# A change to a kernel

A Trainium2 kernel in Tile for eight cores. Each change is traced through the code before it is run; then its result is given, and at the end why.

## The inputs

From the reference program:

~~~python
kernel_name = 'mk_prb_d2_jaxref_r8_2739e7'
~~~

The reference program's inputs, by name, type and shape, before any split over the cores:

~~~text
L0_attn_hidden_states: bfloat16 [4, 512, 256]
L0_attn_w_qkv: bfloat16 [768, 256]
L0_attn_b_qkv: bfloat16 [768]
L0_attn_w_out: bfloat16 [256, 256]
L0_attn_b_out: bfloat16 [256]
L0_ffn_gate_weight: bfloat16 [16, 256]
L0_ffn_w_gate: bfloat16 [16, 256, 176]
L0_ffn_w_up: bfloat16 [16, 256, 176]
L0_ffn_w_down: bfloat16 [16, 176, 256]
L0_ffn_ws_gate: bfloat16 [256, 352]
L0_ffn_ws_up: bfloat16 [256, 352]
L0_ffn_ws_down: bfloat16 [352, 256]
L1_attn_w_qkv: bfloat16 [384, 256]
L1_attn_b_qkv: bfloat16 [384]
L1_attn_w_out: bfloat16 [256, 256]
L1_attn_b_out: bfloat16 [256]
L1_ffn_W1: bfloat16 [7, 256, 256]
L1_ffn_Wg: bfloat16 [7, 256, 256]
L1_ffn_W2: bfloat16 [7, 256, 256]
L1_ffn_Ws1: bfloat16 [256, 256]
L1_ffn_Wsg: bfloat16 [256, 256]
L1_ffn_Ws2: bfloat16 [256, 256]
L1_ffn_gate_w: bfloat16 [256, 7]
L1_ffn_gate_b: bfloat16 [7]
L1_ffn_biases: bfloat16 [7]
~~~

## The kernel

This version passes the check below. Parts that the changes do not touch are left out, as marked.

~~~python
from contextlib import ExitStack
import concourse.bass as bass
from concourse import mybir
from concourse.libnrt import (
    PhysicalAddress,
    get_dma_mask_from_physical,
    logical_to_physical_core_id,
)
# ... lines 9 to 14 stand in the diff
AX = mybir.AxisListType
# ... lines 16 to 22 stand in the diff
    phys = logical_to_physical_core_id(arm.logical - arm.logical % 8 + rank)
    pa = PhysicalAddress.from_phys(phys)
    return pa, get_dma_mask_from_physical(arm.pa.phys, phys)
def kernel(tc, ins, outs):
    with ExitStack() as es:
        _build(tc, ins, outs, es)
def _build(tc, ins, outs, es):
    nc = tc.nc
    cst = es.enter_context(tc.sbuf_pool(name="cst", bufs=1))
    wk = es.enter_context(tc.sbuf_pool(name="wk", bufs=2))
    ps = es.enter_context(tc.psum_pool(name="ps", bufs=1))
    es.enter_context(tc.manual_schedule(engines={ET.PE, ET.DVE, ET.Activation}))
    def st(shape, dt, name):
        return cst.tile(shape, dt, name=name, tag=name)
    def psum_t(shape, dt=F32):
        return ps.tile(shape, dt, name="pt", tag="t", bufs=1)
    def psum_m(shape, dt=F32):
        return ps.tile(shape, dt, name="pm", tag="m", bufs=1)
    def psum_b(shape, dt=F32):
        return ps.tile(shape, dt, name="pb", tag="accb", bufs=1)
    def psum_s(shape, dt=F32):
        return ps.tile(shape, dt, name="pss", tag="s", bufs=2)
    mm = nc.tensor.matmul
    peer = st([128, 2, 2, 128], F16, "peer")
    gat = st([128, 7, 2, 256], BF16, "gat")
    cc = es.enter_context(tc.collective(replica_groups=GROUPS, shared_outs=[peer[:], gat[:]], sems=3))
    recv0, recv1, rv = cc.sems
    dr = es.enter_context(tc.tile_pool(name="dr", bufs=1, space=bass.MemoryType.DRAM))
    V, S, G, T = nc.vector, nc.scalar, nc.gpsimd, nc.tensor
# ... lines 52 to 54 left out
    for i, off in ((0, half * 256), (1, 256 - half * 256)):
        nc.sync.dma_start(
            out=xa[:, 2 * i : 2 * i + 2, :],
            in_=x_in[0, bass.ds(off, 256), :].rearrange("(t p) h -> p t h", p=128),
        )
    wq0 = st([128, 6, 256], BF16, "wq0")
    S.dma_start(out=wq0[:], in_=ins["L0_attn_w_qkv"].rearrange("(c p) h -> p c h", p=128))
    b0row = st([128, 128], BF16, "b0row")
    V.memset(b0row[:], 0.0)
    S.dma_start(out=b0row[0:6, :], in_=ins["L0_attn_b_qkv"].rearrange("(c p) -> c p", p=128))
# ... lines 65 to 67 left out
    nc.sync.dma_start(out=wsg[:], in_=ins["L0_ffn_ws_gate"].rearrange("(k p) f -> p k f", p=128))
    nc.sync.dma_start(out=wsu[:], in_=ins["L0_ffn_ws_up"].rearrange("(k p) f -> p k f", p=128))
    gw0 = st([16, 256], BF16, "gw0")
    nc.sync.dma_start(out=gw0[:], in_=ins["L0_ffn_gate_weight"][:, :])
    wo0 = st([128, 2, 256], BF16, "wo0")
# ... lines 73 to 80 stand in the diff
    cb = (0, 4, 11, 16, 22)
    for i in range(4):
        e0, e1 = eb[i : i + 2]
        for dst, name in ((wg, "L0_ffn_w_gate"), (wu, "L0_ffn_w_up")):
            for k in range(2):
                nc.sync.dma_start(
                    out=dst[:, k, e0:e1, :],
# ... lines 88 to 99 left out
    w1o = st([128, 2, 256], BF16, "w1o")
    nc.sync.dma_start(out=w1o[:], in_=ins["L1_attn_w_out"].rearrange("(c p) h -> p c h", p=128))
# ... lines 102 to 122 left out
    for dst, name in ((W1, "L1_ffn_Ws1"), (Wg, "L1_ffn_Wsg"), (W2, "L1_ffn_Ws2")):
        nc.sync.dma_start(out=dst[:, 7, :, :], in_=ins[name].rearrange("(k p) f -> p k f", p=128))
    for dst, name in ((W1, "L1_ffn_W1"), (Wg, "L1_ffn_Wg"), (W2, "L1_ffn_W2")):
        nc.sync.dma_start(out=dst[:, 0:7, :, :], in_=ins[name].rearrange("e (k p) f -> p e k f", p=128))
    nc.sync.dma_start(out=bo1[:], in_=ins["L1_attn_b_out"][:].partition_broadcast(128))
    id32 = st([128, 128], F32, "id32")
    id16 = st([128, 128], F16, "id16")
    idb = st([128, 128], BF16, "idb")
    idm = st([128, 128], BF16, "idm")
    for t, v in ((id16, 1.0), (idb, 1.0), (id32, 1.0), (idm, 1.0 / 64)):
        G.memset(t[:], 0.0)
# ... lines 134 to 141 stand in the diff
    Wz1 = st([128, 2, 128], BF16, "Wz1")
    V.memset(Wz1[:], 0.0)
    sel = st([128, 2816], F16, "sel")
    for lo, hi in ((0, 768), (768, 1792), (1792, 2816)):
        v = sel[:, lo:hi]
        G.memset(v, 1.0)
        G.affine_select(
            out=v, in_=v, compare_op=ALU.is_ge, fill=0.0, base=lo, pattern=[[1, hi - lo]], channel_multiplier=-176
        )
        G.affine_select(
            out=v, in_=v, compare_op=ALU.is_ge, fill=0.0, base=175 - lo, pattern=[[-1, hi - lo]],
# ... lines 153 to 157 left out
    bd = st([128, 4, 32], BF16, "bd")
    bdsel = st([128, 4, 32], BF16, "bdsel")
    G.memset(bdsel[:], 0.0)
    for r in range(4):
        G.memset(bdsel[32 * r : 32 * r + 1, r, :], 1.0)
    offc = st([128, 1], F32, "offc")
    mpad = [st([128, 4, 128], BF16, f"mpad{i}") for i in range(2)]
    for t in mpad:
        G.memset(t[:], 0.0)
    wqp = st([128, 2, 8, 128], BF16, "wqp")
# ... lines 168 to 179 stand in the diff
    xn32 = st([128, 2, 256], F32, "xn32")
    xnT = st([128, 2, 512], F16, "xnT")
    xnT32 = st([128, 2, 256], F32, "xnT32")
    A = st([128, 2, 256], F16, "A")
    woT = st([128, 2, 256], BF16, "woT")
    M0 = st([128, 2, 256], F16, "M0")
# ... lines 186 to 189 left out
    tmpT = st([128, 2, 256], F16, "tmpT")
    xr = st([128, 2, 256], F32, "xr")
    stt = [st([128, 2, 6], F32, f"stt{i}") for i in range(2)]
    mv = [st([128, 2, 2], F32, f"mv{i}") for i in range(2)]
    rs = [st([128, 2], F32, f"rs{i}") for i in range(2)]
    nmr = st([128, 2], F32, "nmr")
    pa = psum_m([128, 2, 256])
    for h1 in range(2):
        for o in range(2):
            mm(pa[:, h1, :], wq0[:, o, 128 * h1 : 128 * h1 + 128], wq0[:, 2 + o, :], start=o == 0, stop=o == 1)
    pb0 = psum_b([128, 6])
    mm(pb0[:], b0row[:], idb[:, 0:6], start=True, stop=True)
    bn(xa, 0, stt[0], 0)
# ... lines 203 to 213 stand in the diff
    V.tensor_copy(b0c[:], pb0[:])
    for t in range(2):
        S.activation(xn32[:, t, :], xa[:, t, :], ACTF.Identity, bias=nmr[:, t : t + 1], scale=rs[0][:, t : t + 1])
# ... lines 217 to 223 stand in the diff
        for t in range(2):
            for k in range(2):
                T.transpose(pt[:, k, t, :], xn[:, 2 * hv + t, 128 * k : 128 * k + 128], id16[:])
        V.tensor_copy(xnT[:, :, 256 * hv : 256 * hv + 256], pt[:].rearrange("p k t c -> p k (t c)"))
    def transpose2(dst, src, psum, cp):
        pt = psum([128, 2, 2, 128], BF16)
        for oc in range(2):
            for k in range(2):
                T.transpose(pt[:, k, oc, :], src[:, oc, 128 * k : 128 * k + 128], idb[:])
        cp(dst[:], pt[:].rearrange("p k o c -> p k (o c)"))
    x_transposes(0)
    pkb = psum_b([128, 2])
    for h2 in range(2):
        for o in range(2):
            mm(pkb[:, h2 : h2 + 1], wq0[:, 2 + o, 128 * h2 : 128 * h2 + 128], b0c[:, o : o + 1], start=o == 0, stop=o == 1)
    V.tensor_scalar(kb[:], pkb[:], 1.0 / 16, None, ALU.mult)
    ptm = psum_m([128, 2, 256])
# ... lines 241 to 247 stand in the diff
        V.tensor_scalar(tmpT[:, h2, :], ptm[:, h2, :], 1.0 / 16, kb[:, h2 : h2 + 1], ALU.mult, ALU.add)
    x_transposes(1)
    def gate_w():
        pt = psum_t([128, 2, 128])
        for qt in range(2):
            mm(pt[:, qt, :], Wz[:, qt, :], id16[:], start=True, stop=True)
        V.tensor_copy(WT0[:], pt[:].rearrange("p q c -> p (q c)"))
    def m0_mm():
        pm_ = psum_t([128, 2, 256])
        for h1 in range(2):
            for o in range(2):
                mm(pm_[:, h1, :], wq0[:, 4 + o, 128 * h1 : 128 * h1 + 128], woT[:, o, :], start=o == 0, stop=o == 1)
        S.copy(M0[:], pm_[:])
    def rb_mm():
        pb = psum_t([128, 256])
        for o in range(2):
            mm(pb[:], b0c[:, 4 + o : 5 + o].to_broadcast([128, 128]), woT[:, o, :], start=o == 0, stop=o == 1)
        V.tensor_tensor(rb0[:], pb[:], bo0[:], ALU.add)
        for t in range(2):
            G.tensor_tensor(xr[:, t, :], xa[:, t, :], rb0[:], ALU.add)
    PT0 = st([128, 4, 256], F16, "PT0")
    ctxT0 = st([128, 2, 256], F16, "ctxT0")
    def pt_trans(qt):
        pt = psum_t([128, 4, 128], F16)
        for kt in range(4):
            T.transpose(pt[:, kt, :], P0[:, qt, 128 * kt : 128 * kt + 128], id16[:])
        S.copy(PT0[:, :, 128 * qt : 128 * qt + 128], pt[:])
    def ctx_mm():
        pt = psum_t([128, 2, 256])
        for h in range(2):
            for kt in range(4):
                mm(pt[:, h, :], xn[:, kt, 128 * h : 128 * h + 128], PT0[:, kt, :], start=kt == 0, stop=kt == 3)
        S.copy(ctxT0[:], pt[:])
    def up_mm(s, wgate, wup, cols, rhs, tok):
        for which, w in ((0, wgate), (1, wup)):
# ... lines 283 to 290 stand in the diff
    def acc_of(qt):
        if acc0[qt] is None:
            acc0[qt] = ps.tile([128, 256], F32, name=f"acc0{qt}", tag=("acc", "accb")[qt], bufs=1)
        return acc0[qt]
    def att_out():
        for qt in range(2):
            for h in range(2):
                mm(acc_of(qt)[:], ctxT0[:, h, 128 * qt : 128 * qt + 128], M0[:, h, :],
                   start=not st0[qt], stop=False, skip_group_check=True)
                st0[qt] = True
    def up0(i):
        s = psum_s([128, 2, 2, 256])
# ... lines 303 to 305 left out
        else:
            c = 256 * (i - 2)
            cols = [(c, 128), (c + 128, 128)]
            wa, wb_ = (lambda k, c, n: wgf[:, k, c : c + n]), (lambda k, c, n: wuf[:, k, c : c + n])
        up_mm(s, wa, wb_, cols, lambda k: xnT[:, k, 0:256], slice(0, 256))
        n, nn = cols[0][1], len(cols)
        if i < 2:
            sl = wk.tile([128, 2, 256], F32, name="sl2", tag="e1th", bufs=2)
            S.activation(sl[0:n, 0:nn, :], s[0:n, 0, 0:nn, :], ACTF.Tanh, scale=0.5)
        else:
            sl = wk.tile([128, 2, 256], F16, name="sl", tag="e0sl", bufs=3)
            S.activation(sl[0:n, 0:nn, :], s[0:n, 0, 0:nn, :], ACTF.Silu)
        pairs[i] = (s, sl, n, nn)
    def t0(i):
        s, sl, n, nn = pairs[i]
        t = wk.tile([128, 2, 256], F16, name="tt", tag="e0tt", bufs=5)
        if i < 2:
            w = wk.tile([128, 2, 256], F32, name="w2", tag="e1w", bufs=2)
            V.scalar_tensor_tensor(
                w[0:n, 0:nn, :], sl[0:n, 0:nn, :], 1.0, s[0:n, 0, 0:nn, :], ALU.add, ALU.mult
            )
            sl = w
        V.tensor_tensor(t[0:n, 0:nn, :], s[0:n, 1, 0:nn, :], sl[0:n, 0:nn, :], ALU.mult)
        pairs[i] = t
    def wb0(i):
        wb = psum_m([128, 2, 256])
        for ci in range(2):
            c = 256 * (i - 2) + 128 * ci
            mm(wb[:, ci, :], sel[:, c : c + 128], WT0[:], start=True, stop=True)
        a = wk.tile([128, 2, 256], F16, name="aa", tag="e0aa", bufs=11)
        V.tensor_tensor(a[:], wb[:], pairs[i][:], ALU.mult)
        pairs[i] = a
    def down0(i, qt, last=False):
        if i == 0:
            ch = [(wsd[:, 0, :], 128), (wsd[:, 1, :], 128)]
        elif i == 1:
# ... lines 342 to 344 left out
        for ci, (w, n) in enumerate(ch):
            mm(acc_of(qt)[:], pairs[i][0:n, ci, 128 * qt : 128 * qt + 128], w,
               start=not st0[qt], stop=last and ci == len(ch) - 1, skip_group_check=True)
            st0[qt] = True
# ... lines 349 to 355 stand in the diff
        for k in range(2):
            for oc in range(3):
                T.transpose(pt[:, k, oc, :], w1q[:, oc, 128 * k : 128 * k + 128], idb[:])
        for k in range(2):
            for a in range(2):
                S.copy(
# ... lines 362 to 364 left out
            S.copy(
                wkp[:, k, :, :].rearrange("p a (r e) -> p a r e", r=4)[:, :, :, 0:8],
                pt[:, k, 2, 0:64].rearrange("p (a r d) -> p a r d", a=2, r=4),
            )
        S.copy(wv1[:], pt[:, :, 2, 64:128])
    def prep_b():
        pt = psum_t([128, 10])
        mm(pt[:], brow[:].rearrange("p r e -> p (r e)"), idb[:, 0:10], start=True, stop=True)
        V.tensor_copy(bq1[:], pt[:, 0:8])
        V.scalar_tensor_tensor(bk1[:], col8[:].to_broadcast([128, 2]), 64.0, pt[:, 8:10], ALU.mult, ALU.add)
        V.tensor_copy(gw1f[:], gw1[:])
        V.tensor_scalar(offc[:], col8[:], -OFF * 8.0 ** 0.5 / 64, None, ALU.mult)
        G.tensor_scalar(W2[:, 7, :, :], W2[:, 7, :, :], 0.5, None, ALU.mult)
    def prep_bd():
        pt = psum_t([128, 128])
        mm(pt[:], ones8[:], bdsel[:].rearrange("p r e -> p (r e)"), start=True, stop=True)
        V.tensor_copy(bd[:].rearrange("p r e -> p (r e)"), pt[:])
# ... lines 382 to 384 left out
    pg = psum_t([128, 2, 16], BF16)
    for k in range(2):
        T.transpose(pg[:, k, :], gw0[:, 128 * k : 128 * k + 128], idb[0:16, 0:16])
    V.tensor_copy(gT0[:], pg[:])
    p32 = psum_m([128, 2, 2, 128], F32)
    for t in range(2):
        for k in range(2):
            T.transpose(p32[:, k, t, :], xn32[:, t, 128 * k : 128 * k + 128], id32[:])
    S.copy(xnT32[:], p32[:].rearrange("p k t c -> p k (t c)"))
    P0 = st([128, 2, 512], F16, "P0")
    nm0 = st([128, 2], F32, "nm0")
    sm0 = st([128, 2], F32, "sm0")
    psc = [psum_b([128, 512]), psum_t([128, 512])]
    for qt in range(2):
# ... lines 399 to 401 left out
    for qt in range(2):
        V.tensor_reduce(nm0[:, qt : qt + 1], psc[qt][:], AX.X, ALU.max, negate=True)
        S.activation(P0[:, qt, :], psc[qt][:], ACTF.Exp, bias=nm0[:, qt : qt + 1], accum_out=sm0[:, qt : qt + 1])
    plg = psum_m([128, 2, 16])
    for qt in range(2):
        for k in range(2):
            mm(plg[:, qt, :], xnT32[:, k, 128 * qt : 128 * qt + 128], gT0[:, k, :], start=k == 0, stop=k == 1)
# ... lines 409 to 414 left out
    WT0 = st([128, 256], F16, "WT0")
    V.tensor_copy(lg0[:], plg[:])
    for qt in range(2):
        V.max(mx0[:, qt, :], lg0[:, qt, :])
    V.tensor_scalar(ng0[:], mx0[:, :, 0], -1.0, None, ALU.mult)
    for qt in range(2):
        S.activation(ex0[:, qt, :], lg0[:, qt, :], ACTF.Exp, bias=ng0[:, qt : qt + 1], accum_out=sg0[:, qt : qt + 1])
    S.preload_act_table(ACTF.Silu)
    V.reciprocal(sm0[:], sm0[:])
    for qt in range(2):
        V.tensor_scalar(P0[:, qt, :], P0[:, qt, :], sm0[:, qt : qt + 1], None, ALU.mult)
    V.reciprocal(sg0[:], sg0[:])
    for qt in range(2):
        V.scalar_tensor_tensor(Wt0[:, qt, :], lg0[:, qt, :], mx0[:, qt, 3:4], ex0[:, qt, :], ALU.is_ge, ALU.mult)
        V.tensor_scalar(Wz[:, qt, 0:16], Wt0[:, qt, :], sg0[:, qt : qt + 1], None, ALU.mult)
    NP = 13
    HOLD = 6
    def prep_sd():
        G.tensor_scalar(wsd[:, 0:2, :], wsd[:, 0:2, :], 0.5, None, ALU.mult)
        G.tensor_scalar(wsd[0:96, 2, :], wsd[0:96, 2, :], 0.5, None, ALU.mult)
    prep_sd()
    extra = {
        2: [lambda: transpose2(woT, wo0, psum_b, S.copy)],
        3: [gate_w],
        4: [lambda: pt_trans(0)],
        5: [lambda: pt_trans(1)],
        6: [m0_mm],
        7: [ctx_mm],
# ... lines 443 to 449 stand in the diff
        for f in extra.get(i, []):
            f()
        if i - 1 >= 3:
            wb0(i - 1)
# ... lines 454 to 472 left out
    down0(NP - 1, 0, last=True)
    x1 = st([128, 2, 256], F32, "x1")
    y32 = st([128, 2, 256], F32, "y32")
    yT32 = st([128, 2, 2, 128], F32, "yT32")
    yT = st([128, 2, 2, 128], F16, "yT")
# ... lines 478 to 499 stand in the diff
            cc.remote_dma(dst, yT[:, t, :, :], remote_sem=sem, pid=pa_.pnc, routing_id=pa_.rid, dma_engine_mask=mask)
    def q_proj(t, a, psum, eng):
        pq = psum([128, 4, 128])
        for j in range(4):
            for k in range(2):
                mm(pq[:, j, :], wqp[:, k, 4 * a + j, :], yT[:, t, k, :], start=k == 0, stop=k == 1)
        dst = qT[:, a, :, 128 * t : 128 * t + 128]
        if eng is V:
            V.tensor_tensor(dst, pq[:], bq1[:, 4 * a : 4 * a + 4].unsqueeze(2).to_broadcast([128, 4, 128]), ALU.add)
# ... lines 509 to 556 stand in the diff
    s1 = st([128, 2], F32, "s1")
    pr1 = st([128, 2, 7], F32, "pr1")
    bp1 = st([128, 2, 8], F32, "bp1")
    mx1 = st([128, 2, 8], F32, "mx1")
    w1s = st([128, 2], F32, "w1s")
    Wt1 = st([128, 2, 7], F32, "Wt1")
    G.memset(bp1[:], -1.0e30)
    def gate1_a(psum):
        plg = psum([128, 2, 8])
        for qt in range(2):
            for k in range(2):
                mm(plg[:, qt, 0:7], yT32[:, qt, k, :], gw1f[:, k, :], start=k == 0, stop=k == 1)
        V.tensor_tensor(lg1[:], plg[:, :, 0:7], gb1[:].unsqueeze(1).to_broadcast([128, 2, 7]), ALU.add)
        V.tensor_reduce(ng1[:], lg1[:], AX.X, ALU.max, negate=True)
        for qt in range(2):
            S.activation(ex1[:, qt, :], lg1[:, qt, :], ACTF.Exp, bias=ng1[:, qt : qt + 1], accum_out=s1[:, qt : qt + 1])
    def gate1_b():
        V.reciprocal(s1[:], s1[:])
        for qt in range(2):
            V.tensor_scalar(pr1[:, qt, :], ex1[:, qt, :], s1[:, qt : qt + 1], None, ALU.mult)
        V.tensor_tensor(bp1[:, :, 0:7], pr1[:], bs1[:].unsqueeze(1).to_broadcast([128, 2, 7]), ALU.add)
        for qt in range(2):
            V.max(mx1[:, qt, :], bp1[:, qt, :])
            V.scalar_tensor_tensor(
                Wt1[:, qt, :], bp1[:, qt, 0:7], mx1[:, qt, 2:3], pr1[:, qt, :], ALU.is_ge, ALU.mult,
                accum_out=w1s[:, qt : qt + 1],
            )
        V.reciprocal(w1s[:], w1s[:])
        for qt in range(2):
# ... lines 586 to 592 stand in the diff
            tt1[e] = wk.tile([128, 2, 256], BF16, name="tt1", tag="e0aa", bufs=11)
        return tt1[e]
    ups = {}
    WT1 = st([8, 256], BF16, "WT1")
    WB1 = st([128, 7, 256], BF16, "WB1")
    def up1_mm(e, toks):
        if e not in ups:
            ups[e] = psum_s([128, 2, 2, 256])
        for t in toks:
            up_mm(
                ups[e], lambda k, c, n: W1[:, e, k, c : c + n], lambda k, c, n: Wg[:, e, k, c : c + n],
                [(0, 128), (128, 128)], (lambda k: yT[:, :, k, :]) if t is None else (lambda k: yT[:, t, k, :]),
                slice(0, 256) if t is None else slice(128 * t, 128 * t + 128),
            )
    def act1(e):
        s = ups[e]
        th = wk.tile([128, 2, 256], F32, name="th", tag="e1th", bufs=2)
        w = wk.tile([128, 2, 256], F32, name="w", tag="e1w", bufs=2)
# ... lines 611 to 626 stand in the diff
            mm(pt[:, qt, :], Wz1[:, qt, :], idb[:], start=True, stop=True)
        V.tensor_copy(WT1[:], pt[0:8, :, :].rearrange("p q c -> p (q c)"))
        wdr = dr.tile([8, 256], BF16, name="wdr")
        nc.sync.dma_start(out=wdr[:], in_=WT1[:])
        nc.sync.dma_start(
            out=WB1[:].rearrange("p e t -> p (e t)"),
            in_=wdr[0:7, :].rearrange("e t -> (e t)").partition_broadcast(128),
        )
    a1s = {}
    def mul1(e):
        if e < 7:
            G.tensor_tensor(tt1[e][:], tt1[e][:], WB1[:, e, :].unsqueeze(1).to_broadcast([128, 2, 256]), ALU.mult)
        a1s[e] = tt1[e][:]
    def down1(e, last=False):
        if accs[0] is None:
            accs[0] = ps.tile([128, 2, 256], F32, name="acc1", tag="acc", bufs=1)
        for ci in range(2):
            for qt in range(2):
                mm(accs[0][:, qt, :], a1s[e][:, ci, 128 * qt : 128 * qt + 128], W2[:, e, ci, :],
# ... lines 646 to 795 stand in the diff
        if r == 0:
            cc.wait_entry_barrier(synchronizes=[gat[:]])
            nc.sync.dma_start(out=ov[:, 0, :, :], in_=xo[:])
            n = 0
            for o in range(1, 8):
                src = logical_to_physical_core_id(arm.logical + o)
                n += bin(get_dma_mask_from_physical(src, arm.pa.phys)).count("1")
            cc.wait_inc(rv, n, acquire=[gat[:]])
            nc.sync.dma_start(out=ov[:, 1:8, :, :], in_=gat[:])
        else:
            pa_, mask = _route(arm, 0)
            cc.remote_dma(gat[:, r - 1, :, :], xo[:], remote_sem=rv, pid=pa_.pnc, routing_id=pa_.rid, dma_engine_mask=mask)
~~~

## The check

Each version is built for the chip and then run in the instruction-level simulator with its race detector on. The run must end, and the outputs must be finite and agree with the reference within bounds. A version can fail by a data race, a semaphore race, a deadlock, NaN or inf, wrong values, a read of memory that it has not written, or a refusal by the build. The simulator fills memory that was never written with NaN and refuses most reads of bytes that still belong to an earlier tile. Tile gives a tile its slot at its first write; tiles of one tag take their slots in the order in which the code first writes them, while other ready work may be reordered; a deadlock over slots is found when the kernel is built.

## Change 1, to the kernel above

~~~diff
--- before.py
+++ after.py
@@ -9,6 +9,7 @@
 F32 = mybir.dt.float32
 BF16 = mybir.dt.bfloat16
 U8 = mybir.dt.uint8
+I32 = mybir.dt.int32
 F16 = mybir.dt.float16
 ALU = mybir.AluOpType
 ACTF = mybir.ActivationFunctionType
@@ -16,7 +17,8 @@
 ET = mybir.EngineType
 GROUPS = [list(range(8))]
 EPS = 1e-5
-OFF = 64.0
+OFF = 72.0
+DEN_MAX = 1.0e34
 def input_shard_spec():
     return {"L0_attn_hidden_states": (("core_a", "core_b"), None, None)}
 def _route(arm, rank):
@@ -73,8 +75,10 @@
     nc.sync.dma_start(out=wo0[:], in_=ins["L0_attn_w_out"].rearrange("(c p) h -> p c h", p=128))
     bo0 = st([128, 256], BF16, "bo0")
     nc.sync.dma_start(out=bo0[:], in_=ins["L0_attn_b_out"][:].partition_broadcast(128))
-    wg = st([128, 2, 16, 176], BF16, "wg")
-    wu = st([128, 2, 16, 176], BF16, "wu")
+    wg, wu = (
+        wk.tile([128, 8192], BF16, name=n, tag="PT", bufs=2)[:, 0:5632].rearrange("p (k e f) -> p k e f", k=2, e=16)
+        for n in ("wg", "wu")
+    )
     wd = st([128, 22, 256], BF16, "wd")
     wd_v = ins["L0_ffn_w_down"].rearrange("e f h -> (e f) h").rearrange("(c p) h -> p c h", p=128)
     eb = (0, 3, 8, 12, 16)
@@ -134,8 +138,9 @@
         G.affine_select(
             out=t[:], in_=t[:], compare_op=ALU.not_equal, fill=v, base=0, pattern=[[-1, 128]], channel_multiplier=1
         )
-    epst = st([128, 1], F32, "epst")
-    V.memset(epst[:], EPS)
+    nhalf = st([128, 2], F32, "nhalf")
+    V.memset(nhalf[:], -0.5)
+    ve = [st([128, 2], F32, f"ve{i}") for i in range(2)]
     col8 = st([128, 1], F32, "col8")
     Wz = st([128, 2, 128], F16, "Wz")
     V.memset(Wz[:], 0.0)
@@ -168,12 +173,17 @@
     G.memset(wqp[:], 0.0)
     wkp = st([128, 2, 2, 128], BF16, "wkp")
     G.memset(wkp[:], 0.0)
-    vp = st([128, 4, 8, 9], BF16, "vp")
-    G.memset(vp[:], 1.0)
+    vp = st([128, 4, 8, 32], BF16, "vp")
+    G.memset(vp[:], 0.0)
+    ones32 = st([128, 32], BF16, "ones32")
+    V.memset(ones32[:], 1.0)
+    w1oP = st([128, 2, 2, 4, 128], BF16, "w1oP")
+    G.memset(w1oP[:], 0.0)
     def bn(src, t, stt, i):
         V.bn_stats(stt[:, i, :], src[:, t, :])
-    def rstd(rs, mv):
-        S.activation(rs[:], mv[:, :, 1], ACTF.Sqrt, bias=epst[:])
+    def rstd(i, c=slice(0, 2)):
+        V.tensor_scalar(ve[i][:, c], mv[i][:, c, 1], EPS, None, ALU.add)
+        G.tensor_tensor(rs[i][:, c], ve[i][:, c], nhalf[:, c], ALU.pow)
     def norm_to(dst, src, mv, rs, t, i):
         V.tensor_scalar(dst[:, t, :], src[:, t, :], mv[:, i, 0:1], rs[:, i : i + 1], ALU.subtract, ALU.mult)
     xn = st([128, 4, 256], F16, "xn")
@@ -203,11 +213,10 @@
     bn(xa, 1, stt[0], 1)
     V.bn_aggr(mv[0][:, 0, :], stt[0][:, 0, :])
     V.bn_aggr(mv[0][:, 1, :], stt[0][:, 1, :])
-    rstd(rs[0], mv[0])
+    rstd(0)
     V.tensor_reduce(col8[:], id32[:, 8::32], AX.X, ALU.add)
     bn(xa, 2, stt[1], 0)
     S.copy(A[:], pa[:])
-    V.reciprocal(rs[0][:], rs[0][:])
     norm_to(xn, xa, mv[0], rs[0], 0, 0)
     norm_to(xn, xa, mv[0], rs[0], 1, 1)
     V.scalar_tensor_tensor(nmr[:], mv[0][:, :, 0], -1.0, rs[0][:], ALU.mult, ALU.mult)
@@ -217,7 +226,7 @@
     bn(xa, 3, stt[1], 1)
     V.bn_aggr(mv[1][:, 0, :], stt[1][:, 0, :])
     V.bn_aggr(mv[1][:, 1, :], stt[1][:, 1, :])
-    rstd(rs[1], mv[1])
+    rstd(1)
     S.preload_act_table(ACTF.Exp)
     def x_transposes(hv):
         pt = psum_t([128, 2, 2, 128], F16)
@@ -241,7 +250,6 @@
     for h2 in range(2):
         for h1 in range(2):
             mm(ptm[:, h2, :], A[:, h1, 128 * h2 : 128 * h2 + 128], xnT[:, h1, 0:256], start=h1 == 0, stop=h1 == 1)
-    V.reciprocal(rs[1][:], rs[1][:])
     norm_to(xn, xa, mv[1], rs[1], 2, 0)
     norm_to(xn, xa, mv[1], rs[1], 3, 1)
     for h2 in range(2):
@@ -283,8 +291,8 @@
             for ci, (c, n) in enumerate(cols):
                 for k in range(2):
                     mm(s[0:n, which, ci, tok], w(k, c, n), rhs(k), start=k == 0, stop=k == 1)
-    wgf = wg[:].rearrange("p k e f -> p k (e f)")
-    wuf = wu[:].rearrange("p k e f -> p k (e f)")
+    wgf = wg.rearrange("p k e f -> p k (e f)")
+    wuf = wu.rearrange("p k e f -> p k (e f)")
     acc0 = [None, None]
     st0 = [False, False]
     pairs = {}
@@ -349,7 +357,20 @@
     wv1 = st([128, 2, 64], BF16, "wv1")
     bq1 = st([128, 8], F32, "bq1")
     bk1 = st([128, 2], F32, "bk1")
-    w1oT = st([128, 2, 256], BF16, "w1oT")
+    woP = st([128, 2, 4, 256], BF16, "woP")
+    def prep_wo():
+        for a in range(2):
+            for oc in range(2):
+                G.tensor_copy(
+                    w1oP[:, oc, a, :, :].rearrange("p j (r e) -> p j r e", r=4)[:, :, :, 0:8],
+                    w1o[:, oc, 128 * a : 128 * a + 128].rearrange("p (r j d) -> p j r d", r=4, j=4),
+                )
+    def prep_wo_t(a):
+        pt = psum_t([128, 4, 2, 128], BF16)
+        for j in range(4):
+            for oc in range(2):
+                T.transpose(pt[:, j, oc, :], w1oP[:, oc, a, j, :], idb[:])
+        S.copy(woP[:, a, :, :], pt[:].rearrange("p j o c -> p j (o c)"))
     gw1f = st([128, 2, 7], F32, "gw1f")
     def prep_q():
         pt = psum_t([128, 2, 3, 128], BF16)
@@ -443,7 +464,8 @@
         8: [rb_mm, att_out],
         9: [prep_q],
         10: [prep_b],
-        11: [prep_bd, lambda: transpose2(w1oT, w1o, psum_t, S.copy)],
+        11: [prep_bd, prep_wo, lambda: prep_wo_t(0)],
+        12: [lambda: prep_wo_t(1)],
     }
     for i in range(2, NP):
         up0(i)
@@ -478,22 +500,25 @@
     qT = st([128, 2, 4, 256], F16, "qT")
     kT = st([128, 2, 512], F16, "kT")
     SC = 8.0 ** -0.5
-    def x1_add(t):
+    post = {}
+    turn = [0]
+    def nb(shape, dt=F32):
+        turn[0] ^= 1
+        return (psum_m, psum_b)[turn[0]](shape, dt)
+    def x1_stats(t):
         V.tensor_tensor(x1[:, t, :], acc0[t][:], xr[:, t, :], ALU.add)
-    def x1_stats(t):
         bn(x1, t, stt[0], t)
         V.bn_aggr(mv[0][:, t, :], stt[0][:, t, :])
-        S.activation(rs[1][:, t : t + 1], mv[0][:, t, 1:2], ACTF.Sqrt, bias=epst[:])
+        rstd(0, slice(t, t + 1))
     def y_norm(t):
-        V.reciprocal(rs[1][:, t : t + 1], rs[1][:, t : t + 1])
-        V.tensor_scalar(y32[:, t, :], x1[:, t, :], mv[0][:, t, 0:1], rs[1][:, t : t + 1], ALU.subtract, ALU.mult)
+        V.tensor_scalar(y32[:, t, :], x1[:, t, :], mv[0][:, t, 0:1], rs[0][:, t : t + 1], ALU.subtract, ALU.mult)
         G.tensor_tensor(x1[:, t, :], x1[:, t, :], bo1[:], ALU.add)
-    def y_trans(t):
+    def y_trans(t, cp):
         pt = psum_m([128, 2, 128], F32)
         for k in range(2):
             T.transpose(pt[:, k, :], y32[:, t, 128 * k : 128 * k + 128], id32[:])
-        V.tensor_copy(yT[:, t, :, :], pt[:])
-        return pt
+        cp(yT[:, t, :, :], pt[:])
+        S.copy(yT32[:, t, :, :], pt[:])
     def send(t, dst, sem):
         for arm in tc.SwitchCoreId([ET.Pool], n=128):
             pa_, mask = _route(arm, (arm.logical % 8) ^ 1)
@@ -509,48 +534,46 @@
         else:
             for j in range(4):
                 S.activation(dst[:, j, :], pq[:, j, :], ACTF.Identity, bias=bq1[:, 4 * a + j : 4 * a + j + 1])
-    def k_mm(src, psum):
-        p = psum([128, 2, 2, 128])
+    sq = st([128, 2, 512], BF16, "sq")
+    nw = st([128, 2, 128], F32, "nw")
+    mk = st([128, 2, 128], U8, "mk")
+    ks = st([128, 2, 128], F16, "ks")
+    bdm = bd[:].rearrange("p r e -> p (r e)")
+    def blk(b):
+        return slice(128 * b, 128 * b + 128)
+    def k_mm(src, t, b, psum, eng):
+        p = psum([128, 2, 128])
         for a in range(2):
             for k in range(2):
-                mm(p[:, a, :, :], wkp[:, k, a, :], src[:, :, k, :], start=k == 0, stop=k == 1)
-        return p
-    def v_mm(src, psum):
+                mm(p[:, a, :], wkp[:, k, a, :], src[:, t, k, :], start=k == 0, stop=k == 1)
+        for a in range(2):
+            S.activation(sq[:, a, blk(b)], p[:, a, :], ACTF.Square, bias=bk1[:, a : a + 1])
+        if eng is V:
+            V.tensor_tensor(kT[:, :, blk(b)], p[:], bk1[:].unsqueeze(2).to_broadcast([128, 2, 128]), ALU.add)
+        else:
+            for a in range(2):
+                S.activation(kT[:, a, blk(b)], p[:, a, :], ACTF.Identity, bias=bk1[:, a : a + 1])
+    def challenge(b, psum):
+        pn = psum([128, 2, 128])
+        for a in range(2):
+            mm(pn[:, a, :], bdm, sq[:, a, blk(b)], start=True, stop=True)
+        if b == 0:
+            S.copy(nw[:], pn[:])
+            S.copy(ks[:], kT[:, :, blk(0)])
+            return
+        V.tensor_tensor(mk[:], pn[:], nw[:], ALU.is_ge)
+        V.copy_predicated(ks[:], mk[:], kT[:, :, blk(b)])
+        if b < 3:
+            V.tensor_tensor(nw[:], pn[:], nw[:], ALU.max)
+    def v_proj(src, hv, psum):
         p = psum([128, 2, 64])
         for t in range(2):
             for k in range(2):
                 mm(p[:, t, :], src[:, t, k, :], wv1[:, k, :], start=k == 0, stop=k == 1)
-        return p
-    def k_ev(p, hv):
-        v = kT[:, :, 256 * hv : 256 * hv + 256]
-        for a in range(2):
-            S.activation(
-                sq[:, a, 256 * hv : 256 * hv + 256], p[:, a, :, :].rearrange("p t c -> p (t c)"), ACTF.Square,
-                bias=bk1[:, a : a + 1],
-            )
-        V.tensor_tensor(
-            v, p[:].rearrange("p a t c -> p a (t c)"), bk1[:].unsqueeze(2).to_broadcast([128, 2, 256]), ALU.add
-        )
-    def v_ev(p, hv):
         V.tensor_tensor(
             vp[:, 2 * hv : 2 * hv + 2, :, 0:8], p[:].rearrange("p t (g d) -> p t g d", g=8),
             bv1[:].rearrange("p (g d) -> p g d", g=8).unsqueeze(1).to_broadcast([128, 2, 8, 8]), ALU.add,
         )
-    sq = st([128, 2, 512], BF16, "sq")
-    nw = st([128, 2, 2, 128], F32, "nw")
-    mk = st([128, 2, 128], U8, "mk")
-    ks = st([128, 2, 128], F16, "ks")
-    bdm = bd[:].rearrange("p r e -> p (r e)")
-    def challenge(pn, b, blk, last):
-        V.tensor_tensor(mk[:], pn[:, :, 128 * b : 128 * b + 128], nw[:, :, 0, :], ALU.is_ge)
-        V.copy_predicated(ks[:], mk[:], kT[:, :, 128 * blk : 128 * blk + 128])
-        if not last:
-            V.tensor_tensor(nw[:, :, 0, :], pn[:, :, 128 * b : 128 * b + 128], nw[:, :, 0, :], ALU.max)
-    def norms(hv, psum):
-        pn = psum([128, 2, 256])
-        for a in range(2):
-            mm(pn[:, a, :], bdm, sq[:, a, 256 * hv : 256 * hv + 256], start=True, stop=True)
-        return pn
     lg1 = st([128, 2, 7], F32, "lg1")
     ex1 = st([128, 2, 7], F32, "ex1")
     ng1 = st([128, 2], F32, "ng1")
@@ -586,7 +609,6 @@
             V.tensor_scalar(Wz1[:, qt, 0:7], Wt1[:, qt, :], w1s[:, qt : qt + 1], 0.5, ALU.mult, ALU.mult)
     started = [False]
     accs = [None]
-    ctx1 = st([128, 2, 256], F16, "ctx1")
     tt1 = {}
     def tt_of(e):
         if e not in tt1:
@@ -611,16 +633,20 @@
         S.activation(th[:], s[:, 0, :, :], ACTF.Tanh, scale=0.5)
         V.scalar_tensor_tensor(w[:], th[:], 1.0, s[:, 0, :, :], ALU.add, ALU.mult)
         V.tensor_tensor(tt_of(e)[:], s[:, 1, :, :], w[:], ALU.mult)
-    def half1(e, ci):
-        s = psum_m([128, 2, 256])
+    def half1(n, e, ci):
+        s = nb([128, 2, 256])
         for which, wt in ((0, W1), (1, Wg)):
             for k in range(2):
                 mm(s[:, which, :], wt[:, e, k, 128 * ci : 128 * ci + 128], yT[:, :, k, :], start=k == 0, stop=k == 1)
-        th = wk.tile([128, 256], F32, name="thh", tag="e1thh", bufs=2)
-        w = wk.tile([128, 256], F32, name="wh", tag="e1wh", bufs=2)
-        S.activation(th[:], s[:, 0, :], ACTF.Tanh, scale=0.5)
-        V.scalar_tensor_tensor(w[:], th[:], 1.0, s[:, 0, :], ALU.add, ALU.mult)
-        V.tensor_tensor(tt_of(e)[:, ci, :], s[:, 1, :], w[:], ALU.mult)
+        def rest():
+            th = wk.tile([128, 256], F32, name="thh", tag="e1thh", bufs=2)
+            w = wk.tile([128, 256], F32, name="wh", tag="e1wh", bufs=2)
+            S.activation(th[:], s[:, 0, :], ACTF.Tanh, scale=0.5)
+            V.scalar_tensor_tensor(w[:], th[:], 1.0, s[:, 0, :], ALU.add, ALU.mult)
+            V.tensor_tensor(tt_of(e)[:, ci, :], s[:, 1, :], w[:], ALU.mult)
+            if ci == 1:
+                mul1(e)
+        post.setdefault(n + 1, []).append(rest)
     def wb1(psum):
         pt = psum([128, 2, 128])
         for qt in range(2):
@@ -646,150 +672,210 @@
                    start=not started[0], stop=last and ci == 1 and qt == 1, skip_group_check=True)
                 started[0] = True
     units = [(0, 0), (0, 1), (1, 0), (1, 1)]
-    def max_part(u, r, psum):
+    PTs = {}
+    sps = {}
+    avs = {}
+    ctxP = st([128, 2, 2, 4, 128], F16, "ctxP")
+    rmin = st([128, 256], F32, "rmin")
+    rm = st([128, 4], F32, "rm")
+    xo = st([128, 2, 256], BF16, "xo")
+    V.memset(rm[:], 1.0)
+    G.memset(rmin[:], -1.0)
+    def max_part(u, r):
         qt, a = units[u]
-        p = psum([128, 4, 128])
+        p = nb([128, 4, 128])
         for j in range(4):
             mm(p[:, j, :], qT[32 * r : 32 * r + 9, a, j, 128 * qt : 128 * qt + 128],
                ks[32 * r : 32 * r + 9, a, :], start=True, stop=True)
         V.tensor_reduce(mpad[u % 2][:, :, 32 * r + 8], p[:], AX.X, ALU.max, negate=True)
-    def max_add(u, psum, halves=(None,)):
+    def shift_add(u, pr, off):
         qt, a = units[u]
-        pt = psum([128, 4, 128])
+        pt = nb([128, 4, 128])
         for j in range(4):
             mm(pt[:, j, :], mpad[u % 2][:, j, :], idm[:], start=True, stop=True)
-        for h in halves:
-            pr = slice(0, 128) if h is None else slice(64 * h, 64 * h + 64)
-            qv = qT[pr, a, :, 128 * qt : 128 * qt + 128]
+        qv = qT[pr, a, :, 128 * qt : 128 * qt + 128]
+        if off:
             V.scalar_tensor_tensor(qv, pt[pr], offc[pr, 0:1], qv, ALU.add, ALU.add)
-    PTs = {}
-    def st_mm(s, kt):
-        u, rp = divmod(s, 2)
+        else:
+            V.tensor_tensor(qv, pt[pr], qv, ALU.add)
+    def st_mm(n):
+        u, rp, kt = n // 8, n // 4 % 2, n % 4
         qt, a = units[u]
-        if kt == 0:
-            PTs[s] = wk.tile([128, 4, 2, 4, 128], BF16, name="PT", tag="PT", bufs=2)
+        if n % 8 == 0:
+            PTs[u] = wk.tile([128, 8192], BF16, name="PT", tag="PT", bufs=2)[:].rearrange(
+                "p (kt rp ri j q) -> p kt rp ri j q", kt=4, rp=2, ri=2, j=4
+            )
         p = psum_s([128, 2, 512])
         for ri in range(2):
             r = 2 * rp + ri
-            mm(p[:, ri, :], kT[32 * r : 32 * r + 9, a, 128 * kt : 128 * kt + 128],
+            mm(p[:, ri, :], kT[32 * r : 32 * r + 9, a, blk(kt)],
                qT[32 * r : 32 * r + 9, a, :, 128 * qt : 128 * qt + 128], start=True, stop=True)
-        S.activation(PTs[s][:, kt, :, :, :], p[:].rearrange("p r (j q) -> p r j q", j=4), ACTF.Exp, scale=SC)
-    rcs = st([128, 8, 2, 4], F32, "rcs")
-    def av_mm(s):
-        u, rp = divmod(s, 2)
+        sps[n] = p
+    def exp(n):
+        u, rp, kt = n // 8, n // 4 % 2, n % 4
+        S.activation(PTs[u][:, kt, rp], sps[n][:].rearrange("p r (j q) -> p r j q", j=4), ACTF.Exp, scale=SC)
+    def av(u, jp, kt, rs_, psum):
         qt, a = units[u]
-        pt = psum_t([128, 2, 4, 9])
-        for ri in range(2):
-            for j in range(4):
-                for kt in range(4):
-                    mm(pt[:, ri, j, :], PTs[s][:, kt, ri, j, :], vp[:, kt, 4 * a + 2 * rp + ri, :],
-                       start=kt == 0, stop=kt == 3)
-        rc = rcs[:, s, :, :]
-        V.reciprocal(rc, pt[:, :, :, 8])
-        g0 = 4 * a + 2 * rp
-        dst = ctx1[:, qt, 32 * g0 : 32 * g0 + 64].rearrange("p (r j d) -> p r j d", r=2, j=4)
-        V.tensor_tensor(dst, pt[:, :, :, 0:8], rc.unsqueeze(3).to_broadcast([128, 2, 4, 8]), ALU.mult)
-    xo = st([128, 2, 256], BF16, "xo")
-    ctxT = st([128, 2, 2, 128], F16, "ctxT")
+        if (u, jp) not in avs:
+            avs[u, jp] = psum([128, 2, 256])
+        p = avs[u, jp]
+        for w in range(2):
+            for r in rs_:
+                mm(p[32 * r : 32 * r + 32, w, :], ones32[:] if w else vp[:, kt, 4 * a + r, :],
+                   PTs[u][:, kt, r // 2, r % 2, 2 * jp : 2 * jp + 2, :],
+                   start=w == 0 and kt == 0, stop=w == 1 and kt == 3, skip_group_check=True)
+    def av_fin(u, jp, low=None):
+        qt, a = units[u]
+        p = avs.pop((u, jp))
+        rec = wk.tile([128, 256], F32, name="rec", tag="rec", bufs=2)
+        V.reciprocal(rec[:], p[:, 1, :])
+        V.tensor_tensor(
+            ctxP[:, qt, a, 2 * jp : 2 * jp + 2, :], p[:, 0, :].rearrange("p (j q) -> p j q", j=2),
+            rec[:].rearrange("p (j q) -> p j q", j=2), ALU.mult,
+        )
+        if low == "pool":
+            G.scalar_tensor_tensor(rmin[:], rec[:], 1.0 / DEN_MAX, rmin[:], ALU.is_lt, ALU.add)
+        elif low is not None:
+            V.tensor_reduce(rm[:, low : low + 1], rec[:], AX.X, ALU.min)
     def moe_add():
         for qt in range(2):
             V.tensor_tensor(x1[:, qt, :], accs[0][:, qt, :], x1[:, qt, :], ALU.add)
-    def out_proj(qt):
-        pt = psum_t([128, 2, 128], F16)
-        for k in range(2):
-            T.transpose(pt[:, k, :], ctx1[:, qt, 128 * k : 128 * k + 128], id16[:])
-        V.tensor_copy(ctxT[:, qt, :, :], pt[:])
-        po = psum_b([128, 256])
-        for k in range(2):
-            mm(po[:], ctxT[:, qt, k, :], w1oT[:, k, :], start=k == 0, stop=k == 1)
-        V.tensor_tensor(xo[:, qt, :], po[:], x1[:, qt, :], ALU.add)
-    x1_add(0)
+    po = {}
+    def out_mm(qt, a):
+        if qt not in po:
+            po[qt] = psum_m([128, 256])
+        for j in range(4):
+            mm(po[qt][:], ctxP[:, qt, a, j, :], woP[:, a, j, :], start=a == 0 and j == 0, stop=a == 1 and j == 3,
+               skip_group_check=True)
+    def out_add(qt):
+        V.tensor_tensor(xo[:, qt, :], po.pop(qt)[:], x1[:, qt, :], ALU.add)
     x1_stats(0)
     for i in range(HOLD + 2, NP):
         down0(i, 1, last=i == NP - 1)
     y_norm(0)
-    x1_add(1)
+    S.preload_act_table(ACTF.Exp)
+    y_trans(0, S.copy)
+    send(0, peer[:, 0, :, :], recv0)
     x1_stats(1)
-    S.preload_act_table(ACTF.Exp)
-    py = y_trans(0)
-    S.copy(yT32[:, 0, :, :], py[:])
-    send(0, peer[:, 0, :, :], recv0)
+    k_mm(yT, 0, 0, psum_b, S)
     q_proj(0, 0, psum_t, S)
-    up1_mm(7, [0])
     y_norm(1)
-    py = y_trans(1)
-    S.copy(yT32[:, 1, :, :], py[:])
+    y_trans(1, V.tensor_copy)
     send(1, peer[:, 1, :, :], recv1)
     cc.wait_inc(recv0, 16, acquire=[peer[:, 0, :, :]])
     cc.wait_inc(recv1, 16, acquire=[peer[:, 1, :, :]])
-    pk = k_mm(yT, psum_b)
-    k_ev(pk, 0)
-    up1_mm(7, [1])
-    pv = v_mm(yT, psum_m)
-    v_ev(pv, 0)
+    challenge(0, psum_b)
+    k_mm(yT, 1, 1, psum_t, V)
+    up1_mm(7, [None])
+    challenge(1, psum_b)
+    v_proj(yT, 0, psum_m)
     act1(7)
-    pn = norms(0, psum_t)
-    S.copy(nw[:], pn[:].rearrange("p a (b c) -> p a b c", b=2))
-    S.copy(ks[:], kT[:, :, 0:128])
-    V.tensor_tensor(mk[:], nw[:, :, 1, :], nw[:, :, 0, :], ALU.is_ge)
-    V.copy_predicated(ks[:], mk[:], kT[:, :, 128:256])
-    V.tensor_tensor(nw[:, :, 0, :], nw[:, :, 0, :], nw[:, :, 1, :], ALU.max)
     up1_mm(0, [None])
+    q_proj(0, 1, psum_t, S)
+    k_mm(peer, 0, 2, psum_b, V)
     act1(0)
-    q_proj(0, 1, psum_m, S)
-    pk = k_mm(peer, psum_b)
-    k_ev(pk, 1)
-    pv = v_mm(peer, psum_t)
-    v_ev(pv, 1)
-    pn = norms(1, psum_m)
-    challenge(pn, 0, 2, False)
-    challenge(pn, 1, 3, True)
-    q_proj(1, 0, psum_t, S)
-    for r in range(2):
-        max_part(0, r, (psum_b, psum_m)[r])
-    max_add(0, psum_t, [0])
-    for r in range(2, 4):
-        max_part(0, r, (psum_b, psum_m)[r % 2])
-    gate1_a(psum_b)
-    q_proj(1, 1, psum_m, S)
+    challenge(2, psum_m)
+    k_mm(peer, 1, 3, psum_t, V)
+    challenge(3, psum_m)
+    v_proj(peer, 1, psum_b)
+    max_part(0, 0)
+    max_part(0, 1)
+    shift_add(0, slice(0, 64), True)
     mul1(7)
+    allp = slice(0, 128)
     fill = {
-        (0, 0): [lambda: max_add(0, psum_t, [1]), lambda: max_part(1, 0, psum_b)],
-        (0, 1): [lambda: max_part(1, 1, psum_b), lambda: half1(1, 0)],
-        (0, 2): [lambda: max_part(1, 2, psum_b), lambda: down1(7)],
-        (0, 3): [lambda: max_part(1, 3, psum_b), lambda: half1(1, 1)],
-        (1, 1): [lambda: max_add(1, psum_b), gate1_b],
-        (1, 2): [lambda: half1(2, 0)],
-        (1, 3): [lambda: wb1(psum_b), lambda: half1(2, 1)],
-        (2, 0): [lambda: max_part(2, 0, psum_b), lambda: mul1(0), lambda: mul1(1), lambda: mul1(2)],
-        (2, 1): [lambda: half1(3, 0)],
-        (2, 2): [lambda: max_part(2, 1, psum_b)],
-        (2, 3): [lambda: half1(3, 1), lambda: max_part(2, 2, psum_b)],
-        (3, 0): [lambda: max_part(2, 3, psum_b), lambda: mul1(3)],
-        (3, 1): [lambda: half1(4, 0), lambda: down1(0)],
-        (3, 2): [lambda: max_add(2, psum_b)],
-        (3, 3): [lambda: half1(4, 1), lambda: down1(1)],
-        (4, 0): [lambda: max_part(3, 0, psum_b), lambda: mul1(4)],
-        (4, 1): [lambda: half1(5, 0), lambda: down1(2)],
-        (4, 2): [lambda: max_part(3, 1, psum_b)],
-        (4, 3): [lambda: half1(5, 1), lambda: max_part(3, 2, psum_b), lambda: down1(3)],
-        (5, 0): [lambda: max_part(3, 3, psum_b), lambda: mul1(5)],
-        (5, 1): [lambda: half1(6, 0)],
-        (5, 2): [lambda: max_add(3, psum_b), lambda: down1(4)],
-        (5, 3): [lambda: half1(6, 1), lambda: mul1(6)],
-        (6, 1): [lambda: down1(5)],
-        (6, 3): [lambda: down1(6, last=True), moe_add],
-        (7, 1): [lambda: out_proj(0)],
+        0: [lambda n: max_part(0, 2), lambda n: max_part(0, 3)],
+        1: [lambda n: shift_add(0, slice(64, 128), True), lambda n: gate1_a(nb)],
+        2: [lambda n: max_part(1, 0), lambda n: gate1_b()],
+        3: [lambda n: max_part(1, 1), lambda n: wb1(nb), lambda n: mul1(0)],
+        4: [lambda n: max_part(1, 2), lambda n: down1(7)],
+        5: [lambda n: max_part(1, 3), lambda n: q_proj(1, 0, nb, V)],
+        6: [lambda n: shift_add(1, allp, True)],
+        7: [lambda n: q_proj(1, 1, nb, V), lambda n: half1(n, 1, 0)],
+        8: [lambda n: half1(n, 1, 1)],
+        9: [lambda n: max_part(2, 0)],
+        10: [lambda n: half1(n, 2, 0)],
+        11: [lambda n: max_part(2, 1)],
+        12: [lambda n: half1(n, 2, 1), lambda n: max_part(2, 2)],
+        13: [lambda n: max_part(2, 3), lambda n: down1(0)],
+        14: [lambda n: shift_add(2, allp, True), lambda n: half1(n, 3, 0)],
+        15: [lambda n: half1(n, 3, 1)],
+        16: [lambda n: down1(1)],
+        17: [lambda n: max_part(3, 0), lambda n: half1(n, 4, 0)],
+        18: [lambda n: max_part(3, 1)],
+        19: [lambda n: half1(n, 4, 1), lambda n: down1(2)],
+        20: [lambda n: max_part(3, 2)],
+        21: [lambda n: half1(n, 5, 0), lambda n: max_part(3, 3)],
+        22: [lambda n: shift_add(3, allp, True), lambda n: down1(3)],
+        23: [lambda n: half1(n, 5, 1)],
+        24: [lambda n: half1(n, 6, 0)],
+        25: [lambda n: half1(n, 6, 1)],
+        26: [lambda n: down1(4)],
+        27: [lambda n: out_mm(0, 0), lambda n: out_mm(0, 1)],
+        28: [lambda n: down1(5)],
+        30: [lambda n: down1(6, last=True), lambda n: moe_add(), lambda n: out_add(0), lambda n: out_mm(1, 0)],
     }
-    for s in range(8):
-        for kt in range(4):
-            st_mm(s, kt)
-            if kt == 1 and s >= 1:
-                av_mm(s - 1)
-            for f in fill.get((s, kt), []):
-                f()
-    av_mm(7)
-    out_proj(1)
+    st_mm(0)
+    for n in range(32):
+        exp(n)
+        if n < 31:
+            st_mm(n + 1)
+        for f in post.get(n, []):
+            f()
+        for f in fill.get(n, []):
+            f(n)
+        pieces = []
+        if 8 <= n < 24:
+            pieces = [(n // 8 - 1, n % 8 // 4, n % 4)]
+        elif 24 <= n < 28:
+            pieces = [(2, (n - 24) // 2, 2 * (n % 2) + i) for i in range(2)]
+        for u, jp, kt in pieces:
+            av(u, jp, kt, range(4), psum_t)
+            if kt == 3:
+                av_fin(u, jp, "pool")
+        for rp, kts in {28: [(0, (0, 1))], 29: [(0, (2, 3))], 30: [(1, (0, 1))], 31: [(1, (2, 3))]}.get(n, []):
+            for kt in kts:
+                for jp in range(2):
+                    av(3, jp, kt, (2 * rp, 2 * rp + 1), (psum_t, psum_b)[jp])
+        if n == 30:
+            V.tensor_reduce(rm[:, 2:3], rmin[:], AX.X, ALU.max, negate=True)
+    av_fin(3, 0, 0)
+    av_fin(3, 1, 1)
+    out_mm(1, 1)
+    f01 = st([128, 4], BF16, "f01")
+    fi = st([1, 1], I32, "fi")
+    V.tensor_scalar(f01[:], rm[:], 1.0 / DEN_MAX, None, ALU.is_lt)
+    pf = psum_t([1, 4])
+    mm(pf[:], ones32[:, 0:1], f01[:], start=True, stop=True)
+    with nc.allow_low_precision("counts of at most 512"):
+        V.tensor_reduce(fi[:], pf[:], AX.X, ALU.add)
+    out_add(1)
+    bad = nc.values_load(
+        fi[:], engines=(ET.PE, ET.DVE, ET.Activation, ET.Pool, ET.SP), min_val=0, max_val=512
+    )
+    with tc.If(bad > 0, preferred_fallthrough_block=False):
+        for u in range(4):
+            qt, a = units[u]
+            for r in range(4):
+                for jp in range(2):
+                    p = psum_s([128, 2, 512])
+                    for ji in range(2):
+                        j = 2 * jp + ji
+                        mm(p[:, ji, :], qT[32 * r : 32 * r + 9, a, j, 128 * qt : 128 * qt + 128],
+                           kT[32 * r : 32 * r + 9, a, :], start=True, stop=True)
+                    V.tensor_reduce(mpad[u % 2][:, 2 * jp : 2 * jp + 2, 32 * r + 8], p[:], AX.X, ALU.max, negate=True)
+            shift_add(u, allp, False)
+            for n in range(8 * u, 8 * u + 8):
+                st_mm(n)
+                exp(n)
+            for jp in range(2):
+                for kt in range(4):
+                    av(u, jp, kt, range(4), psum_t)
+                av_fin(u, jp)
+            if u % 2:
+                out_mm(qt, 0)
+                out_mm(qt, 1)
+                out_add(qt)
     ov = outs[0].rearrange("b s h -> (b s) h").rearrange("(r t p) h -> p r t h", t=2, p=128)
     for arm in tc.SwitchCoreId([ET.Pool, ET.SP], n=128):
         r = arm.logical % 8
~~~

### Trace

1. The hunks in order.
 - Header: `I32`, `OFF` 64→72, `DEN_MAX`.
 - `wg`/`wu` become two tiles of tag `PT` (bufs=2, 16384 B each).
 - `epst` gives way to `nhalf`, `ve`.
 - `vp` widens to 32 columns; `ones32` and `w1oP` are new; `rstd` uses VectorE add and GpSimd pow.
 - The `V.reciprocal` lines on `rs[0][:]` and `rs[1][:]` go.
 - `wgf`/`wuf` views.
 - `woP`, `prep_wo`, `prep_wo_t` on tag `t`; `extra` 11 and 12.
 - `x1_stats`, `y_norm`, `y_trans`, and `nb` alternating tags `m`/`accb`.
 - `k_mm`, `challenge` per 128-token block; `v_proj` per half of two blocks.
 - `half1` splits, with its tail deferred through `post`.
 - Attention: `PT` per unit, `av` into four partition quadrants, `ctxP`, `out_mm`.
 - New 32-trip loop, overflow flag, `tc.If` fallback.

2. Space. PSUM: `t`, `m`, `accb`, `acc` take one bank each and `s` takes 2×2, so 8 of 8. `[128,4,2,128]` BF16 is 2048 B, `[128,2,256]` F32 is 2048 B, `[128,2,512]` F32 is two banks. SBUF growth: `PT` now holds `wg`/`wu`, saving 6144 B. `vp` +1472, `w1oP`, `woP` and `ctxP` +4096 each, `rec` +2048, `rmin` +1024, less `w1oT`, `ctx1`, `ctxT`, half of `nw`, and `rcs`. Net is about +6.4 KiB; the total cannot be formed because declarations are left out.

3. Slots of `PT`. `wg` takes one and `wu` the other. `PTs[0]` is first written by `exp(0)`, after `up0(12)`, the last reader of `wgf`. `PTs[1]` is first written at n=8 and takes the `wu` slot. `PTs[2]` is written at n=16; its slot's readers `av(0,1,3)` are issued at n=15. `PTs[3]` is written at n=24, after `av(1,1,3)` at n=23. In the fallback, unit 0 reuses the slot last read at n=27 and unit 1 the one read at n=31. Writers never precede releasing readers in the trace: no slot cycle.

4. Is the view of `wg` right? 2·16·176 = 5632, exactly the slice, so `f`=176. `wgf` then takes an AP rather than a tile, and the diff drops the `[:]` accordingly.

5. `rstd`. `ve = var + EPS`, then `ve ** -0.5` equals the old sqrt and reciprocal. All three operands are SBUF, `[128,2]` or `[128,1]`. `rs[0]` now serves layer 1 as well; its first-layer readers precede it and are dependencies. Whether GpSimd accepts `ALU.pow` between tensors the Trainium skill does not say; nothing printed forbids it.

6. Output weights. Old `ctx1` column was `32*(4a+r)+8j+d`. `prep_wo` reads `w1o[:, oc, 128a:…]` as `(r j d)` and puts it at `32r+e`, e<8. Both sides are `[128,4,4,8]`. After transposition, `woP[32r+d, a, j, :]` is that row, with zeros at e≥8 from `G.memset(w1oP[:], 0.0)`. `ctxP[32r+d, qt, a, j, q]` matches. `extra[12]` runs, since i goes to 12.

7. `av`: can one start erase another group? For kt=0 the order is w=0, r=0..3 with start, then w=1, r=0..3 without. The skill's PSUM page says first_mm clears a bank over only the quadrants written, and that clear bits mean overwrite. Output `p[32r:32r+32]` is exactly quadrant r, M=32, so r=1's start leaves r=0's bits. The w=1 columns find clear bits and overwrite; kt=1..3 add. For unit 3, n=28 starts quadrants 0,1 and n=30 starts 2,3, in the same banks but different quadrants. Four column tiles at 0/32/64/96 may share a bank; there is one row tile (K=128). All 128 rows and both halves get written, so the reciprocal reads no stale word.

8. Are the exponentials there before `av`? n=8 reads unit 0 kt 0, written by n=0 and n=4. n=25 reads unit 2 kt 2,3, done by n=23. n=28 reads unit 3 rp 0 kt 0,1 (n=24,25); n=30 reads rp 1 kt 0,1 (n=28,29); n=31 reads kt 2,3, with `exp(31)` issued at the head of that trip. Dependencies cover completion.

9. Row tiles in `st_mm`: `p[:, ri, :]` puts r=2rp and 2rp+1 in separate 2 KiB banks. Fallback maxima use one r per tile. This avoids the two-row-tile collision.

10. PSUM waits: could `nb` meet a held slot? `half1` at n=7 holds one tag until `post[8]`, which runs before `half1(8,1,1)`. At n=12 `half1` and `max_part` alternate tags, and `post[13]` precedes the next use. At n=21 `max_part` takes the other tag, and `post[22]` precedes `shift_add`. n=25's tail runs at n=26. `po[0]` holds `m` from 27 to 30 with no `nb` use; unit 3 takes `t` after `av_fin(2,1)` and `accb` after n=26. `accb` is also `acc0[1]`: its reader `x1_stats(1)` precedes the next `psum_b`. Psum_s tiles of `up1_mm` are drained by `act1` before `st_mm(0)`. No cycle.

11. Expert products: `down1(0)` at 13 follows `mul1(0)` at 3; `down1(1)` at 16 follows post 9; 2: 19 after 13; 3: 22 after 16; 4: 26 after 20; 5: 28 after 24; 6: 30 after 26. `wb1` at n=3 follows `gate1_b` at n=2, and `mul1(0)` follows `wb1`.

12. Query shifts: unit 0 rows 0–63 are shifted before `st_mm(0)`, rows 64–127 at n=1 before `st_mm(4)` at n=3. Unit 1 at n=6 (needed n=7), unit 2 at 14 (15), unit 3 at 22 (23). `q_proj(1,0)` at 5 and `q_proj(1,1)` at 7 precede maxima at 9 and 17.

13. Keys: `challenge(0)` seeds `nw` and `ks`; blocks 1, 2 update both, block 3 only `ks`. `vp` pairs 0–1 come from `yT` and 2–3 from `peer`, matching `kT` blocks. Both `wait_inc` lines precede the `peer` readers.

14. Range: the shift leaves the estimated best at e^-72 ≈ 5e-32, normal in F32 and bf16; the reciprocal near 2e31 is finite. Against 64, overflow headroom grows.

15. Flag: `rmin` starts at -1 and rises by 1 per low reciprocal, so `-max` is 1 when clean. Columns 0,1 hold minima, column 3 stays 1. `f01` is then 0, `pf` is `[1,4]` written whole, `fi` 0. The integer reduce is under `allow_low_precision`. The fallback's names (`sps`, popped `avs`, popped `po`) are fresh, and its shift subtracts the maximum of already shifted scores, without the offset.

16. `y_trans`: ScalarE and VectorE both read one bank in `y_trans(1, V.tensor_copy)`; Tile orders same-bank accesses within one tile, which closes a collision. `av_fin` has one PSUM input per VectorE instruction.

17. Nothing followed to a failure. The riskiest new access is the four-quadrant `av` accumulation, closed by `start=w == 0 and kt == 0` with one quadrant per r. What remains is builder acceptance of pow on GpSimd and of the `If`. The forecast is a pass.

Verdict before the run: it passes the check (chance of passing: 73 in 100).

### Result

The version was refused by the build.

~~~text
ValueError: I-1445: Engine Pool is invalid for TensorScalarPtr instruction. Must be DVE. A scalar_tensor_tensor runs only on the Vector engine (DVE), and the compiler refuses the program. Use nc.vector.scalar_tensor_tensor
~~~

## Trying a fix

The message says that a `scalar_tensor_tensor`, which builds a `TensorScalarPtr` instruction, was put on engine Pool although it runs only on DVE. The one such call among the printed lines is in `av_fin`, added by the change: `G.scalar_tensor_tensor(rmin[:], rec[:], 1.0 / DEN_MAX, rmin[:], ALU.is_lt, ALU.add)`. It is reached with `low="pool"` for units 0 to 2 and both `jp`, six times, first at n=11. Every other printed `scalar_tensor_tensor` is on `V`. A repair can put the count of low reciprocals on an engine that takes the instruction, or split it into instructions that Pool takes. Moving this one line to `V` keeps operands and arithmetic; splitting it on `G` would need a scratch tile and a second instruction.

~~~diff
--- before.py
+++ after.py
@@ -735,5 +735,5 @@
         )
         if low == "pool":
-            G.scalar_tensor_tensor(rmin[:], rec[:], 1.0 / DEN_MAX, rmin[:], ALU.is_lt, ALU.add)
+            V.scalar_tensor_tensor(rmin[:], rec[:], 1.0 / DEN_MAX, rmin[:], ALU.is_lt, ALU.add)
         elif low is not None:
             V.tensor_reduce(rm[:, low : low + 1], rec[:], AX.X, ALU.min)
~~~

The refused instruction now names DVE, and its operands are whole float32 SBUF tiles starting at partition 0. `rmin` is updated in place at the same index, and Tile orders it after the GpSimd memset and before the reduce at n=30. No space or slot is added. The refusal may have hidden others: `ALU.pow` on GpSimd, the integer reduce, `values_load` and the `tc.If` remain untested, and the SBUF total is close to unknown. Chance of passing: 77 in 100.

The patched version passed the check.

The run confirms that the engine was the fault and that the refusal hid no second one: `ALU.pow` on GpSimd, the integer reduce, `values_load` and the `tc.If` also pass the check, though the patched version was not run on a chip. The patch cures the fault. It gives up the change's split of work: the six counting updates now join the `V` instructions, and the label `"pool"` no longer fits. The scratch tile named above as the cost of a split on `G` is not needed: `rec` has no reader after this line, so `G.tensor_scalar` could write the comparison back into `rec` and `G.tensor_tensor` could add it to `rmin`; that split was not run.

## Why change 1 failed

The rule that decides the case comes from the message: the instruction belongs to the Vector engine alone, so its engine is enough for a refusal, whatever its data. `V, S, G, T = nc.vector, nc.scalar, nc.gpsimd, nc.tensor` makes the letter before the call decide. Before the change, every printed call of this kind began with `V.`, and no `rmin` was counted.

On a chip. The build refuses this version, so no program exists and nothing reaches a chip.

The trace in hindsight. Step 16 looked at `av_fin` for "one PSUM input per VectorE instruction" and never asked whether the Pool line in the same function was legal. Step 15 worked out the arithmetic of `rmin` and took the instruction carrying it for granted. Step 5 raised the engine question only for `ALU.pow`, which the patched version keeps and which passes the check.

The printed code gave the hint. The same operation stands on `V` in `t0`, `act1`, `half1`, `prep_b`, `gate1_b` and `shift_add`, and for `nmr` and `Wt0`. The other compute calls printed on `G` are memset, affine_select, tensor_copy, tensor_scalar and tensor_tensor. The Pool form was a new pair of engine and instruction, and the one to doubt.

Step 17 drew its pass from the gaps in steps 15 and 16, and listed only pow and the `If` as open questions for the builder.

To carry over. When a change moves work to GpSimd, check each instruction kind against the engine, not only its memory and dtypes: scalar_tensor_tensor is refused on Pool, while tensor_scalar and tensor_tensor build there in the forms that this kernel uses.
